# A change to a kernel

A Trainium2 kernel in raw Bass. Each change is traced through the code before it is run; then its result is given, and at the end why.

## The inputs

From the reference program:

~~~python
kernel_name = 'mk_seq_postln_d1_jaxref_r8_d602ba'
_drawn_inputs = setup_inputs
def setup_inputs(seed: int=0):
    np.random.seed(seed)
    _w = jnp.asarray
    def _L0_attn_setup():
        import jax, jax.numpy as jnp
        import numpy as np
        DIM = 128
        N_HEADS = 16
        B, T = (2, 256)
        key = jax.random.key(seed)
        ks = jax.random.split(key, 9)
        s = 1.0 / np.sqrt(DIM)
        return {'x': jax.random.normal(ks[0], (B, T, DIM), dtype=jnp.float32), 'Wq': jax.random.normal(ks[1], (DIM, DIM), dtype=jnp.float32) * s, 'bq': jnp.zeros((DIM,), dtype=jnp.float32), 'Wk': jax.random.normal(ks[2], (DIM, DIM), dtype=jnp.float32) * s, 'bk': jnp.zeros((DIM,), dtype=jnp.float32), 'Wv': jax.random.normal(ks[3], (DIM, DIM), dtype=jnp.float32) * s, 'bv': jnp.zeros((DIM,), dtype=jnp.float32), 'Wo': jax.random.normal(ks[4], (DIM, DIM), dtype=jnp.float32) * s, 'bo': jnp.zeros((DIM,), dtype=jnp.float32)}
    _L0_attn_in = _L0_attn_setup()
    def _L0_ffn_setup():
        import jax, jax.numpy as jnp
        import numpy as np
        B, S, D, E, F = (2, 128, 128, 14, 256)
        key = jax.random.key(seed)
        k0, k1, k2, k3 = jax.random.split(key, 4)
        h = jax.random.normal(k0, (B, S, D), jnp.float32)
        gate_w = jax.random.normal(k1, (E, D), jnp.float32) * 0.02
        w1 = jax.random.normal(k2, (E, D, F), jnp.float32) * (1.0 / np.sqrt(D).astype(np.float32))
        b1 = jnp.zeros((E, F), jnp.float32)
        w2 = jax.random.normal(k3, (E, F, D), jnp.float32) * (1.0 / np.sqrt(F).astype(np.float32))
        b2 = jnp.zeros((E, D), jnp.float32)
        return {'h': h, 'gate_w': gate_w, 'w1': w1, 'b1': b1, 'w2': w2, 'b2': b2}
    _L0_ffn_in = _L0_ffn_setup()
    _d = {'L0_attn_x': _L0_attn_in['x'], 'L0_attn_Wq': _L0_attn_in['Wq'], 'L0_attn_bq': _L0_attn_in['bq'], 'L0_attn_Wk': _L0_attn_in['Wk'], 'L0_attn_bk': _L0_attn_in['bk'], 'L0_attn_Wv': _L0_attn_in['Wv'], 'L0_attn_bv': _L0_attn_in['bv'], 'L0_attn_Wo': _L0_attn_in['Wo'], 'L0_attn_bo': _L0_attn_in['bo'], 'L0_ffn_gate_w': _L0_ffn_in['gate_w'], 'L0_ffn_w1': _L0_ffn_in['w1'], 'L0_ffn_b1': _L0_ffn_in['b1'], 'L0_ffn_w2': _L0_ffn_in['w2'], 'L0_ffn_b2': _L0_ffn_in['b2']}
    _x0 = _d['L0_attn_x']
    _d['L0_attn_x'] = jax.random.normal(jax.random.fold_in(jax.random.key(seed), 1), (8, 512, 128), dtype=_x0.dtype)
    del _x0
    return _d
def setup_inputs(seed=0):
    import zlib
    import numpy as np
    out = dict(_drawn_inputs(seed))
    spreads = {'L0_attn_bq': (0.0, 0.63),
     'L0_attn_bk': (0.0, 0.8),
     'L0_attn_bv': (0.0, 0.1),
     'L0_attn_bo': (0.0, 0.1),
     'L0_ffn_b1': (0.0, 0.348),
     'L0_ffn_b2': (0.0, 0.1)}
    factors = {}
    for name, (base, spread) in spreads.items():
        noise = np.random.default_rng([zlib.crc32(name.encode()), seed]).standard_normal(out[name].shape)
        drawn = base * np.exp(spread * noise) if base else spread * noise
        out[name] = jnp.asarray(drawn.astype(out[name].dtype))
    for name, factor in factors.items():
        out[name] = (out[name] * factor).astype(out[name].dtype)
    return out
~~~

## The kernel

This version passes the check below. Parts that the changes do not touch are left out, as marked.

~~~python
from contextlib import ExitStack
import concourse.bass as bass
from concourse import mybir
ALU = mybir.AluOpType
ACT = mybir.ActivationFunctionType
AX = mybir.AxisListType
F32 = mybir.dt.float32
F32R = mybir.dt.float32r
BF16 = mybir.dt.bfloat16
I32 = mybir.dt.int32
def post_ln_attention_moe(nc, x, xT, WqT, bq, WkT, bk, WvT, bv, WoT, bo, gateT, w1, b1T, w2, b2, out):
    B, T, D = x.shape
    P = 128
    H = 16
    HD = D // H
    NQ = T // P
    NG = H // 4
    E, _, F = w1.shape
# ... lines 19 to 28 left out
    WR = 4
# ... lines 30 to 36 left out
    NBANK = 10
    NUNIT = 5
    EB = NQ * E
    with ExitStack() as ctx:
        def sb(name, shape, dt=F32):
            return ctx.enter_context(nc.sbuf_tensor(name, shape, dt))
        def sem(name):
            return ctx.enter_context(nc.semaphore(name))
# ... lines 45 to 47 left out
        o_dram = nc.dram_tensor("o_dram", [TOPK * NTOK, D], F32).ap()
        ident = sb("ident", [P, P])
        bident = sb("bident", [P, P], BF16)
        nident = sb("nident", [P, P], BF16)
# ... lines 52 to 59 stand in the diff
        b1_sb = sb("b1_sb", [P, E, FC])
        xT_sb = sb("xT_sb", [P, T])
        xTv_sb = sb("xTv_sb", [P, T])
# ... lines 63 to 66 left out
        vst = sb("vst", [P, NQ, H, 32])
# ... lines 68 to 73 left out
        onT_sb = sb("onT_sb", [P, T])
        xb = sb("xb", [P, NQ, D])
        xbo = sb("xbo", [P, NQ, D])
        y = sb("y", [P, NQ, D])
        st = sb("st", [P, NQ, 6])
        mv = sb("mv", [P, NQ, 2])
        rstd = sb("rstd", [P, NQ])
        vpe = sb("vpe", [P, NQ])
# ... lines 82 to 90 stand in the diff
        tm1 = sb("tm1", [P, NQ, E])
        top = sb("top", [P, 4, NQ])
        hot = [sb("hot_first", [P, NQ, E]), sb("hot_second", [P, NQ, E])]
        hotb = sb("hotb", [P, NQ, E], BF16)
        rank = sb("rank", [P, NQ, E])
# ... lines 96 to 121 left out
        psum = ctx.enter_context(nc.psum_tensor("psum", [P, 8, T], F32))
        ps_s = psum[:, 0:4, :].rearrange("p (s k) t -> p s k t", s=2)
        ps_t = psum[:, 4:6, :]
        ps_o = psum[:, 6, :]
        ps_m = psum[:, 7, :]
        S = {n: sem(n) for n in """
            pool_turn dve_turn sp_turn const_loaded weights_loaded experts_loaded bias_placed tab_T
            idents_ready masks_ready iota_ready const_ready scratch_src scratch_set
            st_zeroed xT_loaded xTv_loaded x_loaded xbo_ready
# ... lines 131 to 143 stand in the diff
        y_scattered = [sem(f"y_scattered_{r}") for r in range(STEP)]
        o_loaded = [sem(f"o_loaded_{u}") for u in range(FIN)]
# ... lines 146 to 154 stand in the diff
        UNIT_PARTS = ([(0, 3, 0)], [(1, 3, 0)], [(0, 2, 0), (0, 0, 3 * P)], [(1, 2, 0), (1, 0, 3 * P)],
                      [(0, 1, 0), (1, 1, 2 * P)])
        M_AT = 3
# ... lines 158 to 169 stand in the diff
        def live(b):
            return not isinstance(b, int) or 0 <= b < B
        def ahead(b, c, n):
            return b + (c + n) // NG, (c + n) % NG
        def owner(b, c, item):
# ... lines 175 to 181 stand in the diff
            n = ORDER.index((c, k))
            bb = b
            for _ in range(3 * len(ORDER)):
                n -= 1
                if n < 0:
                    n, bb = len(ORDER) - 1, bb - 1
                item = MISC[ORDER[n]]
                ob, _, count = owner(bb, ORDER[n][0], item)
# ... lines 190 to 235 left out
        def pad_rows(eng, engine, first, end):
            eng.wait_ge(S["tab_link"], 1)
            _, rows = nc.values_load_multi_w_load_instructions(
# ... lines 239 to 244 left out
        def _(sp):
            def hold(s, n):
                sp.wait_ge(s, n)
                if not isinstance(n, int):
                    sp.sem_inc(S["sp_turn"], 1)
            sp.dma_start(xT_sb[:], xT[0]).then_inc(S["xT_loaded"], 16)
            for dst, src in ((wq_sb, WqT), (wk_sb, WkT), (bq_sb, bq), (bk_sb, bk)):
                sp.dma_start(dst[:], src).then_inc(S["const_loaded"], 16)
            sp.wait_ge(S["scratch_src"], 2)
            for dst, fill in ((dq[:, :, 6:8], 0), (dk[0, :, 1:HD, 6:8], 0), (dk[0, :, 0:1, 6:8], 1),
                              (dk[1, :, 1:HD, 6:8], 0), (dk[1, :, 0:1, 6:8], 1)):
                dims = dst.shape[1]
                sp.dma_start(dst.rearrange("h d r t -> h d (r t)"),
                             filler[:, fill, :].unsqueeze(1).to_broadcast([H, dims, 2 * T])
# ... lines 259 to 267 stand in the diff
                             ).then_inc(S["weights_loaded"], 16)
            def load_experts():
                sp.dma_start(experts[:, :, 0:F], w1.rearrange("e d f -> d e f")).then_inc(S["experts_loaded"], 16)
                for ch in range(FC):
                    sp.dma_start(experts[:, :, W2_AT + P * ch:W2_AT + P * ch + D],
# ... lines 273 to 284 left out
            def store_part(b, name, n, odd):
                d = (dq if name == "q" else dk[odd]).rearrange("h d r t -> (h d) r t")
                if name == "q":
                    rows = {1: d[:, 0:3], 2: d[:, 3:6:2], 3: d[:, 4:5]}[n]
                else:
                    rows = {1: d[:, 2:5], 2: d[:, 1:6:4], 3: d[:, 0:1]}[n]
# ... lines 291 to 299 left out
            def body(b, odd):
                for c in range(NG):
                    nb, ncg = ahead(b, c, 3)
                    if live(nb):
                        if isinstance(nb, int) and nb == 0 and ncg == 0:
                            sp.wait_ge(S["scratch_set"], 16 * 5)
# ... lines 306 to 310 left out
                    if c == 0 and live(b + 1):
                        if not (isinstance(b, int) and b == -1):
                            store_parts(b + 1, "q", 1 - odd)
                        if live(b + 2):
                            hold(filled["q"], b + 2)
                            sp.dma_start(xT_sb[:], xT[bass.ds(b + 2, 1)].rearrange("b d t -> (b d) t")
                                         ).then_inc(S["xT_loaded"], 16)
# ... lines 318 to 324 stand in the diff
                        if not (isinstance(b, int) and b == 0):
                            hold(S["xbo_ready"], b)
                        sp.dma_start(xb[:], x[bass.ds(b, 1)].rearrange("b (i p) d -> p (b i) d", p=P)
                                     ).then_inc(S["x_loaded"], 16)
                    if c == 2 and live(b - 1):
                        hold(S["x1_ready"], b * NQ)
                        sp.dma_start(xr[:, bass.ds((b - 1) * T, T)].rearrange("p (i d) -> p i d", i=NQ),
                                     x1s[1 - odd][0][:, :, 0:D]).then_inc(S["xr_copied"], 16)
# ... lines 333 to 337 left out
            sp.dma_start(xs_dram[DUMP:DUMP + P, :], pad[:]).then_inc(S["padded"], 16)
            sp.wait_ge(S["padded"], 16 * (E + 1))
            sp.wait_ge(S["scattered"], B * NQ * TOPK * 16)
            sp.wait_ge(S["tables_ready"], 1)
# ... lines 342 to 369 left out
        def _(pool):
# ... lines 371 to 395 left out
            pool.memset(pad[:, 0:D], 0.0).then_inc(S["iota_ready"], 1)
# ... lines 397 to 400 left out
            pool.memset(mhalf[:], -0.5).then_inc(S["const_ready"], 1)
            def turn():
                pool.sem_inc(S["pool_turn"], 1)
            def reciprocal_spread(b):
                pool.wait_ge(S["aggr_ready"], NQ * (b + 1))
                turn()
                pool.tensor_scalar(vpe[:], mv[:, :, 1], EPS, None, ALU.add).then_inc(S["vpe_ready"], 1)
                pool.wait_ge(S["vpe_ready"], b + 1)
                turn()
                pool.tensor_tensor(rstd[:], vpe[:], mhalf[:], ALU.pow).then_inc(S["rstd_ready"], 1)
            def body(b, odd):
                for c in range(NG):
# ... lines 413 to 419 stand in the diff
                                    (4, pr[:, 0:4 * T].rearrange("p (n t) -> p n t", t=T)[:, :, 0:P]),
                                    (4, pr[:, 2 * T:4 * T].rearrange("p (n t) -> p n t", t=T)[:, :, 3 * P:4 * P]),
                                    (5, pr[:, 4 * T:5 * T].rearrange("p (n t) -> p n t", t=2 * P)[:, :, 0:P])):
                                pool.wait_ge(S["exp_done"], n + 5 * p + upto)
                                turn()
                                pool.affine_select(out=view, in_=view, compare_op=ALU.is_ge, fill=0.0, base=0,
# ... lines 426 to 441 stand in the diff
                        place_ids(b - 1, 1 - odd)
                    if not live(b):
                        for p in range(2):
                            send_rows(b, c, p, odd)
# ... lines 446 to 505 left out
        def _(act):
# ... lines 507 to 525 left out
            def body(b, odd):
                for c in range(NG):
                    for k in range(NBANK):
# ... lines 529 to 540 left out
                        if k == OT_COPY_AT:
                            ob, oc = ahead(b, c, -1)
                            if live(ob):
                                n = ob * NG + oc
                                act.wait_ge(S["pv_filled"], n + 1)
                                if not (isinstance(n, int) and n == 0):
                                    act.wait_ge(filled["ot"], n)
                                act.activation(oT_sb[:], ps_o, ACT.Copy).then_inc(S["oT_copied"], 1)
                        if live(b):
                            exp_bank(b, c, k)
                        if (c, k) == (2, 7) and live(b - 1):
                            act.wait_ge(S["x1_ready"], NQ * b)
                            act.activation(x1s[1 - odd][1][:, :, 0:D], x1s[1 - odd][0][:, :, 0:D], ACT.Copy
                                           ).then_inc(S["x1b_ready"], 1)
                        for name in ("q", "k"):
                            for n in (1, 2, 3):
                                if MISC.get((c, k - 1 - PART_STEP * (n - 1))) == name:
                                    ob = owner(b, c, name)[0]
                                    if live(ob) and not (isinstance(ob, int) and ob == 0):
                                        take_part(ob, name, n, ps_m)
                        item = MISC.get((c, k - 1) if k else (c - 1, NBANK - 1))
# ... lines 562 to 581 stand in the diff
            batches(act, body)
            pad_rows(act, mybir.EngineType.Activation, E // 2, E)
# ... lines 584 to 586 left out
            def step(j):
                if tile_live(j):
# ... lines 589 to 592 left out
                    act.activation(xsT[:, u % 2, :], psum[:, u % 2, 0:P], ACT.Copy).then_inc(S["xsT_copied"], 1)
                j -= 1
                if tile_live(j):
# ... lines 596 to 599 left out
                    for ch in range(FC):
                        last = act.activation(hT_sb[:, u % 2, P * ch:P * ch + P], psum[:, 2 + u % 2, P * ch:P * ch + P],
                                              ACT.Gelu, bias=w_cur[:, u % WR, B1_AT + ch:B1_AT + ch + 1])
                    last.then_inc(S["gelu_done"], 1)
            for j in range(NT + 1):
                step(j)
            def fin_step(i, r, _):
# ... lines 607 to 609 left out
                for k in range(TOPK):
                    for n in range(NQ):
                        last = act.activation(diag[:, u % 2, k, n, :], ident[:], ACT.Copy,
                                              scale=gw[:, 4 + k, bass.ds(q * NQ + n, 1)])
                last.then_inc(S["diag_ready"], 1)
# ... lines 615 to 617 left out
        def _(pe):
            def score_unit(b, c, u):
# ... lines 620 to 625 stand in the diff
                    bank = ps_s[:, (c + u) % 2, h, :]
                    for e, i, at in UNIT_PARTS[u]:
                        w = P * (i + 1)
                        pe.matmul(bank[:, at:at + w], qst[:, c, e, P * i:P * i + P], kst[:, c, h, e, 0:w],
# ... lines 630 to 638 left out
            def score_bank(b, c, k):
# ... lines 640 to 645 left out
                for g in (2 * pair, 2 * pair + 1):
                    for j in range(NQ):
                        at, w = seg(g, j)
                        if at // T == kk:
                            last = pe.matmul(ps_t[:, k % 2, at % T:at % T + w],
                                             kst[:, c, g % 2, pair, P * j:P * j + P],
                                             qst[:, c, pair, P * j:T], start=True, stop=True)
                last.then_inc(S["st_filled"], 1)
            def pv(b, c, tiles):
# ... lines 655 to 661 stand in the diff
                        pe.wait_ge(drained["ot"], n)
                for j in tiles:
                    for g in range(4):
                        at, w = seg(g, j)
                        last = pe.matmul(ps_o[32 * g:32 * g + 32, P * j:T], vst[:, j, 4 * c + g, :],
                                         probs[:, c % 2, g // 2, at:at + w], start=(j == 0), stop=(j == 2),
                                         skip_group_check=True)
                if 2 in tiles:
                    last.then_inc(S["pv_filled"], 1)
            def turn_maxima(b, c):
                n = b * NG + c
                pe.wait_ge(S["s_reduced"], NUNIT * (n + 1))
                if not (isinstance(n, int) and n < 3):
                    pe.wait_ge(drained["ot"], n - 2)
                pe.transpose(ps_o[0:16, 0:P], nmax[:, c, :], ident[:]).then_inc(filled["m"], 1)
            def turn_back(b, c):
                n = b * NG + c
                pe.wait_ge(S["oT_copied"], n + 1)
                for i in range(NQ):
                    last = pe.transpose(ps_o[:, P * i:P * i + P], oT_sb[:, P * i:P * i + P], ident[:])
                last.then_inc(filled["ot"], 1)
            def project(b, name, bank):
# ... lines 684 to 686 left out
                pe.matmul(bank, (wq_sb if name == "q" else wk_sb)[:], xT_sb[:], start=True, stop=True,
                          skip_group_check=True).then_inc(filled[name], 1)
# ... lines 689 to 694 left out
            def shared(b, c, k, item, odd):
                ob, oc, n = owner(b, c, item)
# ... lines 697 to 701 left out
                elif prev is not None:
                    pe.wait_ge(drained[prev[0]], prev[1])
# ... lines 704 to 734 stand in the diff
                              skip_group_check=True)
                    for i in range(NQ):
                        for o in range(i + 1, NQ):
                            pe.matmul(ps_m[:, E * o:E * o + E], ones[:], hotb[:, i, :], start=False, stop=False,
                                      skip_group_check=True)
                        last = pe.matmul(ps_m[:, EB:EB + E], ones[:], hotb[:, i, :], start=False, stop=(i == NQ - 1),
                                         skip_group_check=True)
                last.then_inc(filled[item], 1)
            def body(b, odd):
                for c in range(NG):
                    sb_, sc_ = ahead(b, c, 2)
                    pb_, pc_ = ahead(b, c, -1)
                    if isinstance(b, int) and b == -1 and c == 2:
# ... lines 748 to 754 stand in the diff
                        if k == M_AT and live(ahead(b, c, 1)[0]):
                            turn_maxima(*ahead(b, c, 1))
                        if k in UNIT_AT and live(sb_):
# ... lines 758 to 762 left out
                        if (c, k) in MISC:
                            shared(b, c, k, MISC[(c, k)], odd)
                        for name in ("q", "k"):
                            for n in (1, 2):
                                if MISC.get((c, k - PART_STEP * n)) == name:
# ... lines 768 to 778 stand in the diff
            pe.transpose(ps_m[0:2, 0:P], tile_tab[:], ident[:]).then_inc(S["tab_T"], 1)
            pe.wait_ge(S["experts_loaded"], 16 * 3)
            pe.wait_ge(S["tables_ready"], 1)
            def step(j):
                if tile_live(j):
# ... lines 784 to 787 left out
                    pe.transpose(psum[:, r % 2, 0:P], xs[:, r, 0:D], ident[:]).then_inc(S["xsT_filled"], 1)
                j -= 1
                if tile_live(j):
# ... lines 791 to 795 left out
                    for ch in range(FC):
                        last = pe.matmul(psum[:, 2 + u % 2, P * ch:P * ch + P], w_cur[:, u % WR, P * ch:P * ch + P],
# ... lines 798 to 800 left out
                if tile_live(j):
# ... lines 802 to 805 left out
                    for ch in range(FC):
                        last = pe.matmul(psum[:, 4 + u % 4, 0:D], hT_sb[:, u % 2, P * ch:P * ch + P],
# ... lines 808 to 812 left out
            def fin_step(i, r, _):
# ... lines 814 to 818 left out
                for n in range(NQ):
                    sums = psum[:, u % 2, P * n:P * n + P]
                    pe.matmul(sums, ident[:], xr[:, bass.ds(q * T + P * n, P)], start=True, stop=False)
                    for k in range(TOPK):
                        last = pe.matmul(sums, diag[:, u % 2, k, n, :], fin[:, u, k, P * n:P * n + P],
                                         start=False, stop=(k == TOPK - 1))
                last.then_inc(S["summed"], 1)
            pipeline(pe, fin_step, B, FIN, 0)
        @block.vector
        def _(dve):
            def linker(s, base):
# ... lines 830 to 832 left out
                    ins.then_inc(s, 1)
                    dve.wait_ge(s, base + n[0])
# ... lines 835 to 842 stand in the diff
                ps = ps_s[:, (c + u) % 2]
                mx = nmax[:, c, :].rearrange("p (h e i) -> p h e i", h=2, e=2)
# ... lines 845 to 850 left out
                for o, i in todo:
                    last = dve.tensor_reduce(o, i, AX.X, ALU.max, negate=True)
                last.then_inc(S["s_reduced"], 1)
            def normalise(b, c):
                n = b * NG + c
                dve.wait_ge(filled["ot"], n + 1)
                if c == 0 and not (isinstance(b, int) and b == 0):
                    dve.wait_ge(filled["on"], b)
                turned = ps_o.rearrange("p (n w) -> p n w", w=32)
                dve.reciprocal(rz[:].unsqueeze(2), turned[:, :, HD:HD + 1]).then_inc(S["rz_ready"], 1)
                dve.wait_ge(S["rz_ready"], n + 1)
                o = o_sb[:].rearrange("p (i c g d) -> p c i g d", i=NQ, c=NG, d=HD)[:, c]
                dve.tensor_tensor(o, ps_o.rearrange("p (i g w) -> p i g w", i=NQ, w=32)[:, :, :, 0:HD],
                                  rz[:].rearrange("p (i g) -> p i g", i=NQ).unsqueeze(3).to_broadcast([P, NQ, 4, HD]),
                                  ALU.mult).then_inc(drained["ot"], 1)
            def low_maxima(c, n):
                dve.wait_ge(S["m_hi"], n + 1)
# ... lines 868 to 874 stand in the diff
                for i in range(NQ):
# ... lines 876 to 894 stand in the diff
                    dve.tensor_tensor(rank[:], ps_m[:, 0:EB].rearrange("p (i e) -> p i e", i=NQ),
                                      nxt[:].unsqueeze(1).to_broadcast([P, NQ, E]), ALU.add
# ... lines 897 to 902 stand in the diff
                dve.wait_ge(S["top_link"], NTOP * b + n)
            def top_part(b, part):
                link = S["top_link"]
# ... lines 906 to 912 stand in the diff
                    top_wait(b, n + 1)
                    dve.tensor_tensor(tmp[:], cur[:], bc(top[:, 2 * k, :]), ALU.is_equal).then_inc(link, 1)
                if part in (1, 4):
                    k, n = (0, 2) if part == 1 else (1, 8)
                    top_wait(b, n)
                    dve.tensor_tensor(tm1[:], tmp[:], rev[:], ALU.mult).then_inc(link, 1)
                    top_wait(b, n + 1)
                    dve.tensor_reduce(top[:, 2 * k + 1, :], tm1[:], AX.X, ALU.max).then_inc(link, 1)
                if part == 2:
                    top_wait(b, 4)
                    dve.tensor_tensor(hot[0][:], rev[:], bc(top[:, 1, :]), ALU.is_equal).then_inc(link, 1)
                    top_wait(b, 5)
                    dve.scalar_tensor_tensor(out=lg2[:], in0=hot[0][:], scalar=-3e38, in1=lg[:], op0=ALU.mult,
                                             op1=ALU.add).then_inc(link, 1)
                if part == 5:
                    top_wait(b, 10)
                    dve.tensor_tensor(hot[1][:], rev[:], bc(top[:, 3, :]), ALU.is_equal).then_inc(link, 1)
# ... lines 930 to 950 left out
            def layernorm_rows(b, rows, odd):
# ... lines 952 to 954 left out
                dve.wait_ge(S["rstd_ready"], b + 1)
                for i in rows:
                    dve.tensor_scalar(x1s[odd][0][:, i, 0:D], y[:, i, :], mv[:, i, 0:1], rstd[:, i:i + 1],
                                      ALU.subtract, ALU.mult).then_inc(S["x1_ready"], 1)
            def body(b, odd):
                for c in range(NG):
                    if isinstance(b, int) and b == -1 and c == 1:
                        dve.memset(ones[:], 1.0).then_inc(S["const_ready"], 1)
                        dve.memset(vst[:, :, :, HD + 1:32], 0.0).then_inc(S["const_ready"], 1)
                        dve.memset(vst[:, :, :, HD:HD + 1], 1.0).then_inc(S["const_ready"], 1)
                        for buffers in x1s:
# ... lines 966 to 972 stand in the diff
                        if k == M_LOW_AT and live(owner(b, c, "m")[0]):
                            _, oc, n = owner(b, c, "m")
                            low_maxima(oc, n)
                        if k in UNIT_AT and live(sb_):
                            reduce_unit(sb_, sc_, UNIT_AT[k])
# ... lines 978 to 988 stand in the diff
                            for part in TOP_AT[c, k]:
                                top_part(b - 1, part)
                        if (c, k) in RANK_AT and live(b - 2):
# ... lines 992 to 998 left out
            dve.wait_ge(drained["rk"], B)
# ... lines 1000 to 1047 left out
            def fin_step(i, r, _):
# ... lines 1049 to 1070 left out
                if tile_live(q, B):
                    dve.wait_ge(S["fin_rstd"], q + 1)
                    for n in range(NQ):
                        rows = fin[:, u, 2, P * n:P * n + P]
                        last = dve.tensor_scalar(rows, rows, fin_mv[:, u % 2, n, 0:1], fin_rs[:, u % 2, n:n + 1],
# ... lines 1076 to 1105 left out
~~~

## The check

Each version is built for the chip and then run in the instruction-level simulator with its race detector on. The run must end, and the outputs must be finite and agree with the reference within bounds. A version can fail by a data race, a semaphore race, a deadlock, NaN or inf, wrong values, a read of memory that it has not written, or a refusal by the build. The simulator fills memory that was never written with NaN and refuses most reads of bytes that still belong to an earlier tile. The race detector takes semaphore waits and drains, with what follows from them, as order. Queue order serves between TensorE's matmuls and transposes, except in the row-tile case below; on another engine it does not order a compute instruction's write after an earlier compute instruction's read, whatever the distance. It also counts as data races, when nothing orders them, two engines on one PSUM bank and 32-partition quadrant, reads included; two matmuls from different row tiles of one tiling mode into one bank and quadrant; and two Pool instructions in which different Q7 cores both read or both write the same 16 partitions, the cores being counted from each operand's start partition. A wait on an engine's compute instruction covers its earlier compute instructions. Most reads of SBUF or PSUM bytes last written under another tensor's name are refused, padding included.

## Change 1, to the kernel above

~~~diff
--- before.py
+++ after.py
@@ -52,8 +52,13 @@
         bmask = sb("bmask", [P, 2, P], BF16)
         tri = sb("tri", [P, P], BF16)
         ones = sb("ones", [P, P], BF16)
-        wq_sb, wk_sb, wv_sb, wo_sb = (sb(n, [P, P]) for n in ("wq_sb", "wk_sb", "wv_sb", "wo_sb"))
+        wq_sb, wk_sb = (sb(n, [P, P]) for n in ("wq_sb", "wk_sb"))
+        DG = D + E
+        wv_sb, wo_sb = (sb(n, [P, DG]) for n in ("wv_sb", "wo_sb"))
         gate_sb = sb("gate_sb", [P, E])
+        mean_w = sb("mean_w", [P, P])
+        turned_w = sb("turned_w", [P, 2, P])
+        bo_lg = sb("bo_lg", [P, E])
         bq_sb, bk_sb, bv_sb = (sb(n, [P, 1]) for n in ("bq_sb", "bk_sb", "bv_sb"))
         bo_bc = sb("bo_bc", [P, D])
         experts = sb("experts", [P, E, WCOLS])
@@ -82,9 +87,10 @@
         mhalf = sb("mhalf", [P, NQ])
         x1s = [[sb(f"x1_{parity}_{choice}", [P, NQ, ROW]) for choice in ("first", "second")]
                for parity in ("even", "odd")]
-        x1T_sb = sb("x1T_sb", [P, T])
         xr = sb("xr", [P, TILES * D])
         rev = sb("rev", [P, NQ, E])
+        x_lg = sb("x_lg", [P, 2, NQ, E])
+        y_lg = sb("y_lg", [P, NQ, E])
         lg = sb("lg", [P, NQ, E])
         lg2 = sb("lg2", [P, NQ, E])
         tmp = sb("tmp", [P, NQ, E])
@@ -131,13 +137,14 @@
             q_parts k_parts q_left k_left q_stored k_stored m_hi
             m_rows st_filled exp_done s_filled s_reduced masked
             pv_filled oT_copied rz_ready
+            gate_loaded gate_means gate_centred w_turned w_turned_out wo_gated gate_folded lg_link
             stats_ready aggr_ready vpe_ready rstd_ready x1_ready x1_ids x1b_ready xr_copied
             top_link hot_ready rank_link pos_ready scattered slot_ready
             gate_exp tab_link tables_ready padded gate_link
             xsT_filled xsT_copied w_copied h_filled gelu_done y_filled y_copied
             diag_ready summed clipped residual_added fin_stats fin_aggr fin_vpe fin_rstd fin_ready
             """.split()}
-        ITEMS = ("m", "ot", "q", "k", "v", "on", "wo", "x1t", "lg", "rk")
+        ITEMS = ("m", "ot", "q", "k", "va", "vb", "on", "woa", "wob", "rk")
         filled = {n: sem(n + "_filled") for n in ITEMS}
         drained = {n: sem(n + "_drained") for n in ITEMS}
         xs_loaded = [sem(f"xs_loaded_{r}") for r in range(STEP)]
@@ -146,9 +153,8 @@
         out_stored = [sem(f"out_stored_{u}") for u in range(FIN)]
         qk_loaded = [sem(f"qk_loaded_{c}") for c in range(NG)]
         MISC = {
-            (0, 2): "q", (0, 9): "v",
-            (1, 2): "on", (1, 5): "wo",
-            (2, 5): "x1t", (2, 8): "lg",
+            (0, 2): "q", (0, 9): "va",
+            (1, 1): "vb", (1, 3): "on", (1, 5): "woa", (1, 7): "wob",
             (3, 2): "k", (3, 9): "rk"}
         PART_STEP = 2
         UNIT_AT = {1: 0, 3: 1, 5: 2, 7: 3, 9: 4}
@@ -158,12 +164,13 @@
         PV_AT = {5: (0,), 6: (1,), 8: (3, 2)}
         PV_MASKS = {0: 4, 1: 4, 3: 5, 2: 6}
         OT_COPY_AT, OT_AT = 9, 0
-        SHARED_AT = {(1, 6): "wo", (2, 9): "lg", (3, 9): "rk"}
+        SHARED_AT = {(1, 6): "woa", (1, 8): "wob", (3, 9): "rk"}
         M_LOW_AT = 3
-        STATS_AT = {(1, 7): (0, 1), (1, 8): (2, 3)}
-        AGGR_AT = (1, 9)
-        LN_AT = {(2, 2): (0, 1), (2, 3): (2, 3)}
-        TOP_AT = {(3, 0): (0,), (3, 1): (1,), (3, 2): (2,), (3, 3): (3,), (3, 4): (4,), (3, 5): (5,), (3, 6): (6,)}
+        STATS_AT = {(1, 7): (0, 1), (1, 9): (2, 3)}
+        AGGR_AT = (2, 0)
+        LOGITS_AT = (2, 4)
+        LN_AT = {(2, 3): (0, 1), (2, 5): (2, 3)}
+        TOP_AT = {(2, 6): (0,), (2, 8): (1,), (3, 0): (2,), (3, 1): (3,), (3, 2): (4,), (3, 4): (5,), (3, 6): (6,)}
         RANK_AT = {(0, 1): (0,), (0, 3): (1,), (0, 5): (2,)}
         NTOP = 13
         SCATTER_AT = {(0, 1): (0, 1), (1, 0): (2,), (1, 1): (3,), (2, 0): (4, 5), (2, 1): (6, 7)}
@@ -175,7 +182,7 @@
             if item == "m":
                 bb, cc = ahead(b, c, 1)
                 return bb, cc, bb * NG + cc
-            bb = b + {"q": 1, "k": 2, "v": 0}.get(item, -1)
+            bb = b + {"q": 1, "k": 2, "va": 0, "vb": 0}.get(item, -1)
             return bb, None, bb
         ORDER = sorted(MISC)
         def before(b, c, k):
@@ -259,9 +266,8 @@
                              ).then_inc(S["scratch_set"], 16)
             def load_weights():
                 sp.dma_start(xTv_sb[:], xT[0]).then_inc(S["xTv_loaded"], 16)
-                for dst, src in ((wv_sb, WvT), (wo_sb, WoT), (bv_sb, bv), (gate_sb, gateT)):
-                    sp.dma_start(dst[:], src).then_inc(S["weights_loaded"], 16)
-                sp.dma_start(bo_bc[:], bo.to_broadcast([P, D])).then_inc(S["weights_loaded"], 16)
+                for dst, src in ((wv_sb[:, 0:D], WvT), (bv_sb[:], bv)):
+                    sp.dma_start(dst, src).then_inc(S["weights_loaded"], 16)
                 sp.dma_start(b1_sb[:], b1T).then_inc(S["weights_loaded"], 16)
                 sp.dma_start(experts[:, :, B2_AT:WCOLS],
                              b2.to_broadcast([P, E * D]).rearrange("p (e d) -> p e d", e=E)
@@ -318,7 +324,7 @@
                     if c == 3 and live(b + 2):
                         store_parts(b + 2, "k", odd)
                     if c == 1 and live(b) and live(b + 1):
-                        hold(filled["v"], b + 1)
+                        hold(filled["vb"], b + 1)
                         sp.dma_start(xTv_sb[:], xT[bass.ds(b + 1, 1)].rearrange("b d t -> (b d) t")
                                      ).then_inc(S["xTv_loaded"], 16)
                     if c == 2 and live(b):
@@ -413,7 +419,7 @@
                     if live(b):
                         n = (b * NG + c) * NBANK
                         for p in range(2):
-                            if c == 1 and p == 1 and live(b - 1):
+                            if c == 2 and p == 0 and live(b - 1):
                                 reciprocal_spread(b - 1)
                             pr = probs[:, c % 2, p, :]
                             for upto, view in (
@@ -426,16 +432,16 @@
                                                    pattern=[[0, view.shape[1]], [1, P]], channel_multiplier=-1
                                                    ).then_inc(S["masked"], 1)
                             send_rows(b, c, p, odd)
-                    if c == 1 and not live(b) and live(b - 1):
+                    if c == 2 and not live(b) and live(b - 1):
                         reciprocal_spread(b - 1)
                     if c == 2 and live(b):
                         pool.wait_ge(S["x_loaded"], 16 * (b + 1))
                         turn()
                         if not (isinstance(b, int) and b == 0):
-                            pool.wait_ge(drained["wo"], b)
+                            pool.wait_ge(drained["wob"], b)
                             turn()
                         else:
-                            pool.wait_ge(S["weights_loaded"], 16 * 7)
+                            pool.wait_ge(S["gate_loaded"], 16 * 3)
                         pool.tensor_tensor(xbo[:], xb[:], bo_bc[:].unsqueeze(1).to_broadcast([P, NQ, D]),
                                            ALU.add).then_inc(S["xbo_ready"], 1)
                     if c == 2 and live(b - 1):
@@ -562,20 +568,23 @@
                         if item is None or not live(owner(b, c, item)[0]):
                             continue
                         ob = owner(b, c, item)[0]
-                        if item == "v":
-                            act.wait_ge(filled["v"], ob + 1)
+                        if item in ("va", "vb"):
+                            first = 0 if item == "va" else 2
+                            halves = ps_m[:, 0:2 * DG].rearrange("p (i w) -> p i w", i=2)
+                            act.wait_ge(filled[item], ob + 1)
                             if isinstance(ob, int) and ob == 0:
-                                act.wait_ge(S["const_ready"], 4)
-                            act.activation(vst[:].rearrange("p i h w -> p (i h) w")[:, :, 0:HD],
-                                           ps_m.rearrange("p (n d) -> p n d", d=HD), ACT.Copy).then_inc(drained["v"], 1)
+                                act.wait_ge(S["const_ready"], 5)
+                            act.activation(vst[:, first:first + 2, :, 0:HD],
+                                           halves[:, :, 0:D].rearrange("p i (h d) -> p i h d", d=HD), ACT.Copy)
+                            act.activation(x_lg[:, odd, first:first + 2, :], halves[:, :, D:DG], ACT.Copy
+                                           ).then_inc(drained[item], 1)
                         if item == "on":
                             act.wait_ge(filled["on"], ob + 1)
                             if isinstance(ob, int) and ob == 0:
-                                act.wait_ge(S["weights_loaded"], 16 * 7)
+                                act.wait_ge(S["weights_loaded"], 16 * 4)
                             act.activation(onT_sb[:], ps_m, ACT.Identity, bias=bv_sb[:, 0:1]).then_inc(drained["on"], 1)
-                        if item == "x1t":
-                            act.wait_ge(filled["x1t"], ob + 1)
-                            act.activation(x1T_sb[:], ps_m, ACT.Copy).then_inc(drained["x1t"], 1)
+            for dst, src in ((gate_sb[:], gateT), (wo_sb[:, 0:D], WoT), (bo_bc[:], bo.to_broadcast([P, D]))):
+                act.dma_start(dst, src).then_inc(S["gate_loaded"], 16)
             for n in (1, 2, 3):
                 take_part(0, "k", n, ps_t[:, 0, :])
                 take_part(0, "q", n, ps_m)
@@ -620,6 +629,8 @@
                 n = (b * NG + c) * NUNIT + u
                 if u == 0:
                     pe.wait_ge(qk_loaded[c], 48 * (b + 1))
+                if isinstance(n, int) and n == 0:
+                    pe.wait_ge(S["wo_gated"], 1)
                 if not (isinstance(n, int) and n < 2):
                     pe.wait_ge(S["s_reduced"], n - 1)
                 for h in range(2):
@@ -655,7 +666,7 @@
                 n = b * NG + c
                 pe.wait_ge(S["masked"], 6 * n + max(PV_MASKS[j] for j in tiles))
                 if 0 in tiles:
-                    pe.wait_ge(drained["v"], b + 1)
+                    pe.wait_ge(drained["vb"], b + 1)
                     if live(ahead(b, c, 2)[0]):
                         pe.wait_ge(drained["m"], n + 3)
                     else:
@@ -704,31 +715,22 @@
                 if item in ("q", "k"):
                     project(ob, item, ps_m)
                     return
-                if item == "v":
-                    if isinstance(ob, int) and ob == 0:
-                        pe.wait_ge(S["weights_loaded"], 16 * 7)
+                halves = ps_m[:, 0:2 * DG].rearrange("p (i w) -> p i w", i=2)
+                if item in ("va", "vb"):
+                    if isinstance(ob, int) and ob == 0 and item == "va":
+                        pe.wait_ge(S["weights_loaded"], 16 * 4)
                     pe.wait_ge(S["xTv_loaded"], 16 * (ob + 1))
-                    for i in range(NQ):
-                        last = pe.matmul(ps_m[:, P * i:P * i + P], xTv_sb[:, P * i:P * i + P], wv_sb[:],
-                                         start=True, stop=True)
+                    for n in range(2):
+                        i = n if item == "va" else n + 2
+                        last = pe.matmul(halves[:, n, :], xTv_sb[:, P * i:P * i + P], wv_sb[:], start=True, stop=True)
                 if item == "on":
                     pe.wait_ge(drained["ot"], NG * (ob + 1))
                     for i in range(NQ):
                         last = pe.transpose(ps_m[:, P * i:P * i + P], o_sb[:, P * i:P * i + P], ident[:])
-                if item == "wo":
-                    pe.wait_ge(drained["on"], ob + 1)
-                    for i in range(NQ):
-                        last = pe.matmul(ps_m[:, P * i:P * i + P], onT_sb[:, P * i:P * i + P], wo_sb[:],
-                                         start=True, stop=True)
-                if item == "x1t":
-                    pe.wait_ge(S["x1_ready"], NQ * (ob + 1))
-                    for i in range(NQ):
-                        last = pe.transpose(ps_m[:, P * i:P * i + P], x1s[1 - odd][0][:, i, 0:D], ident[:])
-                if item == "lg":
-                    pe.wait_ge(drained["x1t"], ob + 1)
-                    for i in range(NQ):
-                        last = pe.matmul(ps_m[:, E * i:E * i + E], x1T_sb[:, P * i:P * i + P], gate_sb[:],
-                                         start=True, stop=True)
+                if item in ("woa", "wob"):
+                    for n in range(2):
+                        i = n if item == "woa" else n + 2
+                        last = pe.matmul(halves[:, n, :], onT_sb[:, P * i:P * i + P], wo_sb[:], start=True, stop=True)
                 if item == "rk":
                     pe.wait_ge(S["hot_ready"], ob + 1)
                     pe.matmul(ps_m[:, 0:EB], tri[:], hotb[:].rearrange("p i e -> p (i e)"), start=True, stop=False,
@@ -748,7 +750,7 @@
                         pe.wait_ge(S["st_zeroed"], 2)
                         pe.wait_ge(S["idents_ready"], 2)
                         pe.wait_ge(S["masks_ready"], 8)
-                        pe.wait_ge(S["const_ready"], 4)
+                        pe.wait_ge(S["const_ready"], 5)
                     for k in range(NBANK):
                         if live(b):
                             score_bank(b, c, k)
@@ -768,11 +770,25 @@
                                     ob = owner(b, c, name)[0]
                                     if live(ob) and not (isinstance(ob, int) and ob == 0):
                                         take_off(ob, name, n, ps_m)
+            def fold_gate():
+                pe.wait_ge(S["gate_loaded"], 16 * 3)
+                pe.wait_ge(S["const_ready"], 2)
+                pe.wait_ge(S["idents_ready"], 2)
+                pe.matmul(psum[:, 3, 0:E], mean_w[:], gate_sb[:], start=True, stop=True).then_inc(S["gate_means"], 1)
+                pe.transpose(psum[:, 2, 0:P], wo_sb[:, 0:D], ident[:])
+                pe.transpose(psum[:, 2, P:2 * P], bo_bc[:], ident[:]).then_inc(S["w_turned"], 1)
+                pe.wait_ge(S["gate_centred"], 1)
+                pe.wait_ge(S["w_turned_out"], 1)
+                for n in range(2):
+                    last = pe.matmul(psum[:, 3, E * n:E * n + E], turned_w[:, n, :], wv_sb[:, D:DG],
+                                     start=True, stop=True)
+                last.then_inc(S["gate_folded"], 1)
             project(0, "k", ps_t[:, 0, :])
             project(0, "q", ps_m)
             for n in (1, 2):
                 take_off(0, "k", n, ps_t[:, 0, :])
                 take_off(0, "q", n, ps_m)
+            fold_gate()
             batches(pe, body)
             pe.wait_ge(drained["rk"], B)
             pe.wait_ge(S["tab_link"], TAB_STEPS)
@@ -835,8 +851,17 @@
                 return link
             dve.memset(filler[:, 0, :], 0.0).then_inc(S["scratch_src"], 1)
             dve.memset(filler[:, 1, :], 1.0).then_inc(S["scratch_src"], 1)
+            dve.memset(mean_w[:], 1.0 / D).then_inc(S["const_ready"], 1)
             for h in range(2):
                 dve.memset(kst[64 * h:64 * h + 64, :, 1 - h, :, :], 0.0).then_inc(S["st_zeroed"], 1)
+            dve.wait_ge(S["gate_means"], 1)
+            dve.tensor_tensor(wv_sb[:, D:DG], gate_sb[:], psum[:, 3, 0:E], ALU.subtract).then_inc(S["gate_centred"], 1)
+            dve.wait_ge(S["w_turned"], 1)
+            dve.tensor_copy(turned_w[:].rearrange("p n w -> p (n w)"), psum[:, 2, 0:2 * P]
+                            ).then_inc(S["w_turned_out"], 1)
+            dve.wait_ge(S["gate_folded"], 1)
+            dve.tensor_copy(bo_lg[:], psum[:, 3, E:2 * E])
+            dve.tensor_copy(wo_sb[:, D:DG], psum[:, 3, 0:E]).then_inc(S["wo_gated"], 1)
             def reduce_unit(b, c, u):
                 n = (b * NG + c) * NUNIT + u
                 dve.wait_ge(S["s_filled"], 2 * n + 2)
@@ -868,7 +893,7 @@
                 dve.tensor_tensor(nmpart[:, c % 2, 1, :], ps_o[0:16, 0:P], nmpart[:, c % 2, 0, :], ALU.subtract
                                   ).then_inc(drained["m"], 1)
             def statistics(b, rows):
-                dve.wait_ge(drained["wo"], b + 1)
+                dve.wait_ge(drained["woa" if rows[0] == 0 else "wob"], b + 1)
                 for i in rows:
                     dve.bn_stats(st[:, i, :], y[:, i, :]).then_inc(S["stats_ready"], 1)
             def aggregates(b):
@@ -876,19 +901,21 @@
                     dve.wait_ge(S["stats_ready"], NQ * b + i + 1)
                     dve.sem_inc(S["dve_turn"], 1)
                     dve.bn_aggr(mv[:, i, :], st[:, i, :]).then_inc(S["aggr_ready"], 1)
-            def shared(b, c, item):
+            def shared(b, c, item, odd):
                 ob, oc, n = owner(b, c, item)
                 if not live(ob):
                     return
                 done = drained[item]
-                if item == "wo":
-                    dve.wait_ge(filled["wo"], ob + 1)
-                    dve.wait_ge(S["xbo_ready"], ob + 1)
-                    dve.tensor_tensor(y[:].rearrange("p i d -> p (i d)"), ps_m,
-                                      xbo[:].rearrange("p i d -> p (i d)"), ALU.add).then_inc(done, 1)
-                if item == "lg":
-                    dve.wait_ge(filled["lg"], ob + 1)
-                    dve.tensor_copy(lg[:].rearrange("p i e -> p (i e)"), ps_m[:, 0:EB]).then_inc(done, 1)
+                if item in ("woa", "wob"):
+                    first = 0 if item == "woa" else 2
+                    halves = ps_m[:, 0:2 * DG].rearrange("p (i w) -> p i w", i=2)
+                    dve.wait_ge(filled[item], ob + 1)
+                    if item == "woa":
+                        dve.wait_ge(S["xbo_ready"], ob + 1)
+                    dve.tensor_tensor(y_lg[:, first:first + 2, :], halves[:, :, D:DG], x_lg[:, 1 - odd, first:first + 2, :],
+                                      ALU.add).then_inc(S["lg_link"], 1)
+                    dve.tensor_tensor(y[:, first:first + 2, :], halves[:, :, 0:D], xbo[:, first:first + 2, :],
+                                      ALU.add).then_inc(done, 1)
                 if item == "rk":
                     dve.wait_ge(filled["rk"], ob + 1)
                     dve.wait_ge(S["top_link"], NTOP * (ob + 1))
@@ -897,6 +924,14 @@
                                       ).then_inc(S["rank_link"], 1)
                     dve.wait_ge(S["rank_link"], 5 * ob + 1)
                     dve.tensor_tensor(nxt[:], nxt[:], ps_m[:, EB:EB + E], ALU.add).then_inc(done, 1)
+            def logits_offset(b):
+                dve.wait_ge(S["lg_link"], 4 * b + 2)
+                dve.tensor_tensor(y_lg[:], y_lg[:], bo_lg[:].unsqueeze(1).to_broadcast([P, NQ, E]), ALU.add
+                                  ).then_inc(S["lg_link"], 1)
+            def logits(b):
+                dve.wait_ge(S["lg_link"], 4 * b + 3)
+                dve.wait_ge(S["rstd_ready"], b + 1)
+                dve.tensor_tensor(lg[:], y_lg[:], bc(rstd[:]), ALU.mult).then_inc(S["lg_link"], 1)
             def bc(a):
                 return a.unsqueeze(2).to_broadcast([P, NQ, E])
             def top_wait(b, n):
@@ -906,7 +941,7 @@
                 if part in (0, 3):
                     k, cur, n = (0, lg, 0) if part == 0 else (1, lg2, 6)
                     if part == 0:
-                        dve.wait_ge(drained["lg"], b + 1)
+                        dve.wait_ge(S["lg_link"], 4 * (b + 1))
                     else:
                         top_wait(b, n)
                     dve.tensor_reduce(top[:, 2 * k, :], cur[:], AX.X, ALU.max).then_inc(link, 1)
@@ -966,7 +1001,7 @@
                             for buffer in buffers:
                                 dve.memset(buffer[:, :, D:ROW], 0.0)
                     if isinstance(b, int) and b == B - 2 and c == 1:
-                        dve.wait_ge(S["weights_loaded"], 16 * 7)
+                        dve.wait_ge(S["weights_loaded"], 16 * 4)
                         dve.tensor_copy(experts[:, :, B1_AT:W2_AT], b1_sb[:]).then_inc(S["bias_placed"], 1)
                     sb_, sc_ = ahead(b, c, 2)
                     for k in range(NBANK):
@@ -978,11 +1013,15 @@
                         if k == OT_AT and live(ahead(b, c, -2)[0]):
                             normalise(*ahead(b, c, -2))
                         if (c, k) in SHARED_AT:
-                            shared(b, c, SHARED_AT[(c, k)])
+                            shared(b, c, SHARED_AT[(c, k)], odd)
                         if (c, k) in STATS_AT and live(b - 1):
                             statistics(b - 1, STATS_AT[c, k])
                         if (c, k) == AGGR_AT and live(b - 1):
                             aggregates(b - 1)
+                        if (c, k) == AGGR_AT and live(b - 1):
+                            logits_offset(b - 1)
+                        if (c, k) == LOGITS_AT and live(b - 1):
+                            logits(b - 1)
                         if (c, k) in LN_AT and live(b - 1):
                             layernorm_rows(b - 1, LN_AT[c, k], 1 - odd)
                         if (c, k) in TOP_AT and live(b - 1):
~~~

### Trace

1. The hunks in order.
   - Buffers: `wv_sb`, `wo_sb` widen to DG = 142. New are `mean_w`, `turned_w`, `bo_lg`, `x_lg`, `y_lg`. `x1T_sb` goes.
   - Semaphores: eight new names. ITEMS has va/vb, woa/wob for v, wo, x1t, lg.
   - MISC, SHARED_AT, STATS_AT, AGGR_AT, LN_AT, TOP_AT move, and LOGITS_AT is new. `owner` knows va, vb.
   - SP: four `weights_loaded` DMAs; the xTv reload holds on `filled["vb"]`.
   - Pool: reciprocal moves to c == 2; xbo waits on wob or `gate_loaded`.
   - ACT: two-half drains, `x_lg` write, three gate DMAs.
   - PE: `wo_gated` wait, va/vb/woa/wob matmuls, `fold_gate` on banks 2 and 3, `const_ready` 5.
   - DVE: `mean_w` memset, fold copies, `y_lg`, offset and logits.

2. Arithmetic. x1 = (y - mean)·rstd, so x1·g = rstd·y·(g - mean(g)). `mean_w` filled with 1/D gives the column means of `gate_sb` on every partition; `wv_sb[:, D:DG]` gets the centred gate gc. With y = x + on·Wo + bo, the parts are x·gc (va/vb columns D:DG), on·(Wo gc), bo·gc. `turned_w[:, 0]` is the [out, in] transpose of WoT, and lhsT.T @ gc gives [in, E], which is right for `wo_sb[:, D:DG]`. The transpose of `bo_bc` has bo in every column, so each row of the product is bo·gc. The algebra closes; fp32 rounding differs at the 1e-6 level, as any order of sums does.

3. Shapes. 2·DG = 284 fp32, inside one 512-word bank. Each matmul writes 142 columns with start=True on disjoint columns. The Trainium skill's PSUM page says `first_mm` clears only bits, not data, and nothing accumulates here. ACT output `vst[:, first:first+2, :, 0:HD]` against `halves[:, :, 0:D]` split by HD is three free dims. The DVE operands take one PSUM input each. Legal.

4. Weight counts. `weights_loaded`: wv, bv, b1, b2 = 4, and waits ask 16*4. `gate_loaded`: gate, wo, bo = 3, waits 16*3. Before it was 4+1+1+1 = 7, consistent.

5. `const_ready`: previously mhalf (Pool) plus ones and two vst memsets = 4; now `mean_w` makes 5. Could the wait for 2 in `fold_gate` be met by other increments? DVE increments for `mean_w`, then waits `gate_means`, which PE raises only after that wait. The remaining three DVE increments are later, so 2 means mhalf and `mean_w` both. Closed.

6. Fold, banks. PE writes bank 3 (`gate_means`), then transposes into bank 2. DVE reads bank 3 after `gate_means` while PE is in bank 2: different banks. DVE reads bank 2 after `w_turned`. PE waits `gate_centred` and `w_turned_out` before rewriting bank 3, and `wv_sb[:, D:DG]` and `turned_w` are then written. DVE reads bank 3 after `gate_folded`. The next user of banks 0-3 is `score_unit`, first called at b = -1, c = 2 with n = 0, which waits `wo_gated` = 1. That covers the earlier `bo_lg` copy too. DVE's `gate_sb` read follows PE's `gate_loaded` wait.

7. Fold, deadlock? DVE stops before its body, after `scratch_src` and `st_zeroed`, which others need. PE reaches `fold_gate` after project and take_off for batch 0, whose partner is ACT's `take_part(0, ...)`; ACT issues its gate DMAs first. No printed line there needs a later DVE increment. The start of Pool and ACT is left out.

8. ps_m sequence in a middle batch b: q (0,2), va (0,9), vb (1,1), on (1,3), woa (1,5), wob (1,7), k (3,2), rk (3,9). Each but va and rk, whose predecessors are q and k, waits `drained[prev]`. ACT drains va at (1,0), vb at (1,2), on at (1,4); DVE drains woa at (1,6), wob at (1,8). Each drain lies one slot after its fill and before the next fill. ACT's (1,2) needs score bank (1,2), which PE issues before `on` at (1,3). No cycle. The removed explicit `drained["on"]` wait: woa's predecessor in ORDER is `on` with the same owner, so the chain wait supplies it.

9. vst. pv of (b-1,3) runs at body(b,0) k = 5..8, before va at (0,9); ACT's write follows `filled`. pv of (b,0) starts at (1,5) and waits `drained["vb"]` b+1, which covers va and the unsignalled vst activation. xTv reload waits `filled["vb"]`, the last reader. Closed.

10. x_lg. ACT writes slot odd in body b; DVE reads slot 1 - odd in body b+1, the same one. RAW: PE waited the vb drain before filling woa. WAR: slot odd is rewritten in body b+2 after `filled["va"]`; PE had waited `drained["wob"]` at k of body b+1, and that increment follows both `x_lg` reads. Closed.

11. y. Is DVE's write of `y` at woa ordered after layernorm's read, now that PE no longer waits `x1_ready`? Queue order does not serve. ACT waits `x1_ready` ≥ NQ*b at (2,7), later drains `on` in the next body; PE waits that and fills woa; DVE waits `filled["woa"]`. Ordered, for `mv` as well.

12. lg_link, batch 0: woa 1, wob 2, offset waits 2 gives 3, logits waits 3 gives 4, top waits 4. Batch 1: waits 6, 7, 8. The rewrite of `y_lg` follows top's wait on 4(b+1). `lg` is rewritten after rk's `top_link` NTOP*(ob+1) wait. `bo_lg` was observed through `wo_gated` and later PE signals.

13. rstd. Stats (1,7) wait woa, (1,9) wait wob; aggregates at (2,0); Pool at c = 2, p = 0 waits `aggr_ready`; layernorm (2,3) and logits (2,4) wait `rstd_ready`. Can Pool be stuck before that? Of the exps it needs those through c = 1 only, while DVE's (2,0) needs pv of (b,0), masked in Pool's c = 0. No cycle. Pool's next `rstd` write follows later bn_aggr instructions, hence the logits read. At b = B the `not live(b)` branch runs it. xbo: Pool waits `drained["wob"]` b, the last reader; wob needs no new `xbo_ready` wait after woa's.

14. top parts now start at (2,6). Scratch readers of the rank stage at (0,·) are partly left out; Pool's `pos_ready` wait for those positions precedes its `rstd` signal, which DVE waited at (2,3). ACT's copy at (2,7) waits rows finished at DVE (2,5). No cycle.

15. Space: added 112 + 512 + 1024 + 56 + 448 + 224 = 2376 bytes, less 2048: about 330 bytes. Eight more semaphores; ITEMS stays at ten.

16. No fault found. The riskiest accesses are the rewrite of `y` without PE's `x1_ready` wait, closed by `act.wait_ge(S["x1_ready"], NQ * b)` ahead of the `on` drain, and the fold in banks 2 and 3, closed by `pe.wait_ge(S["wo_gated"], 1)`. What remains is the unprinted code around `before`, the rank stage and the engine prologues. The forecast is a pass.

Verdict before the run: it passes the check (chance of passing: 83 in 100).

### Result

The version passed the check. It also gave the right result on a Trainium2 chip.

## Why change 1 passed

A near version failed with a data race:

~~~text
PsumBankConflict: PSUM bank conflict (core 0): DVE READ(psum) and the earlier PE WRITE(psum) both use PSUM bank 5, partitions 0-31, and nothing orders them: the earlier instruction is PE instruction #9 and engine DVE is only synchronized with PE instructions through #7.
Prior Instruction I-4228 :  PE Matmult out=[dt.float32@psum_set+2816:[[4096, 128], [1, 128]]] in=[dt.float32@ident_set:[[128, 128], [1, 128]], dt.float32@bo_bc_set:[[128, 128], [1, 128]]] start_tensor_calc=True stop_tensor_calc=True is_transpose=True tile_size=(128, 128) tile_position=(0, 0)  update:S[w_turned]++1
[cut]
~~~

From that version to this one (the hunks that bear on the fault; 7 others are left out):

~~~diff
--- before.py
+++ after.py
@@ -630,4 +630,6 @@
                 if u == 0:
                     pe.wait_ge(qk_loaded[c], 48 * (b + 1))
+                if isinstance(n, int) and n == 0:
+                    pe.wait_ge(S["wo_gated"], 1)
                 if not (isinstance(n, int) and n < 2):
                     pe.wait_ge(S["s_reduced"], n - 1)
@@ -773,15 +772,14 @@
                                         take_off(ob, name, n, ps_m)
             def fold_gate():
-                bank = ps_t[:, 1, :]
                 pe.wait_ge(S["gate_loaded"], 16 * 3)
                 pe.wait_ge(S["const_ready"], 2)
                 pe.wait_ge(S["idents_ready"], 2)
-                pe.matmul(bank[:, 0:E], mean_w[:], gate_sb[:], start=True, stop=True).then_inc(S["gate_means"], 1)
-                pe.transpose(bank[:, P:2 * P], wo_sb[:, 0:D], ident[:])
-                pe.transpose(bank[:, 2 * P:3 * P], bo_bc[:], ident[:]).then_inc(S["w_turned"], 1)
+                pe.matmul(psum[:, 3, 0:E], mean_w[:], gate_sb[:], start=True, stop=True).then_inc(S["gate_means"], 1)
+                pe.transpose(psum[:, 2, 0:P], wo_sb[:, 0:D], ident[:])
+                pe.transpose(psum[:, 2, P:2 * P], bo_bc[:], ident[:]).then_inc(S["w_turned"], 1)
                 pe.wait_ge(S["gate_centred"], 1)
                 pe.wait_ge(S["w_turned_out"], 1)
                 for n in range(2):
-                    last = pe.matmul(bank[:, 3 * P + E * n:3 * P + E * n + E], turned_w[:, n, :], wv_sb[:, D:DG],
+                    last = pe.matmul(psum[:, 3, E * n:E * n + E], turned_w[:, n, :], wv_sb[:, D:DG],
                                      start=True, stop=True)
                 last.then_inc(S["gate_folded"], 1)
@@ -857,12 +855,12 @@
             for h in range(2):
                 dve.memset(kst[64 * h:64 * h + 64, :, 1 - h, :, :], 0.0).then_inc(S["st_zeroed"], 1)
-            bank = ps_t[:, 1, :]
             dve.wait_ge(S["gate_means"], 1)
-            dve.tensor_tensor(wv_sb[:, D:DG], gate_sb[:], bank[:, 0:E], ALU.subtract).then_inc(S["gate_centred"], 1)
+            dve.tensor_tensor(wv_sb[:, D:DG], gate_sb[:], psum[:, 3, 0:E], ALU.subtract).then_inc(S["gate_centred"], 1)
             dve.wait_ge(S["w_turned"], 1)
-            dve.tensor_copy(turned_w[:].rearrange("p n w -> p (n w)"), bank[:, P:3 * P]).then_inc(S["w_turned_out"], 1)
+            dve.tensor_copy(turned_w[:].rearrange("p n w -> p (n w)"), psum[:, 2, 0:2 * P]
+                            ).then_inc(S["w_turned_out"], 1)
             dve.wait_ge(S["gate_folded"], 1)
-            dve.tensor_copy(bo_lg[:], bank[:, 3 * P + E:3 * P + 2 * E])
-            dve.tensor_copy(wo_sb[:, D:DG], bank[:, 3 * P:3 * P + E]).then_inc(S["wo_gated"], 1)
+            dve.tensor_copy(bo_lg[:], psum[:, 3, E:2 * E])
+            dve.tensor_copy(wo_sb[:, D:DG], psum[:, 3, 0:E]).then_inc(S["wo_gated"], 1)
             def reduce_unit(b, c, u):
                 n = (b * NG + c) * NUNIT + u
~~~

The easiest place to break was the gate fold, where TensorE and VectorE work on neighbouring results. After `gate_means` alone, DVE runs `dve.tensor_tensor(wv_sb[:, D:DG], gate_sb[:], psum[:, 3, 0:E], ...)` while PE may still be issuing the two transposes. Those go to `psum[:, 2, ...]`, another bank, so no wait is needed. PE returns to bank 3 only after `gate_centred` and `w_turned_out`.

The near version had everything in `ps_t[:, 1, :]`, which is bank 5. Its message names the second transpose: output offset 2816 = 5·512 + 256, that is `bank[:, 2 * P:3 * P]`, PE instruction #9. DVE was synchronized only through #7, which is likely the means matmul; the DVE read is likely the subtraction, since the message prints only the PE side in full. The columns were disjoint, but the rule, from the PSUM page and the message alike, is per bank and 32-partition quadrant.

Banks 2 and 3 belong to `ps_s`, so the fold's last reads must be ordered before the score matmuls: `pe.wait_ge(S["wo_gated"], 1)` at unit n = 0 comes before any score matmul, and `wo_gated` covers both last DVE reads. The algebra `rstd * y * (g - mean g)` is exact apart from rounding.

The trace in hindsight. The forecast was right. Step 6 decided it: it separated bank 3 from bank 2 and named `wo_gated` as the guard ahead of `score_unit`. Recounted: 4 and 3 weight DMAs, 5 `const_ready` increments, 4 `lg_link` per batch, 2376 − 2048 = 328 bytes, eight new semaphores. Steps 7, 8 and 14 leaned on left-out lines: engine prologues, the end of `before`, the rank stage. The pass settles for the simulator that these hold no deadlock or race; the chip run shows only a right result there.

To carry over. When a producer signals one PSUM result and goes on writing others, check that a consumer released by that signal reads a different bank (or quadrant) from the later writes; disjoint columns are not enough. If scratch is moved into another stage's banks, check the wait before that stage's first write.
